# A change to a kernel

A Trainium2 kernel in raw Bass. Each change is traced through the code before it is run; then its result is given, and at the end why.

## The inputs

From the reference program:

~~~python
kernel_name = 'mk_recurrent_d1_jaxref_r4_177763'
_drawn_inputs = setup_inputs
def setup_inputs(seed: int=0):
    np.random.seed(seed)
    _w = jnp.asarray
    def _L0_attn_setup():
        import jax, jax.numpy as jnp
        import numpy as np
        D_INNER = 512
        D_STATE = 16
        DT_RANK = 128
        BATCH = 2
        SEQLEN = 512
        key = jax.random.key(seed)
        ks = jax.random.split(key, 5)
        x = jax.random.normal(ks[0], (BATCH, SEQLEN, D_INNER), dtype=jnp.float32)
        x_proj_w = jax.random.normal(ks[1], (DT_RANK + 2 * D_STATE, D_INNER), dtype=jnp.float32) * (1.0 / np.sqrt(D_INNER))
        dt_proj_w = jax.random.normal(ks[2], (D_INNER, DT_RANK), dtype=jnp.float32) * (1.0 / np.sqrt(DT_RANK))
        dt_proj_b = jax.random.normal(ks[3], (D_INNER,), dtype=jnp.float32) * 0.1
        a_init = jnp.broadcast_to(jnp.arange(1, D_STATE + 1, dtype=jnp.float32)[None, :], (D_INNER, D_STATE))
        A_log = jnp.log(a_init)
        D_param = jnp.ones((D_INNER,), dtype=jnp.float32)
        return {'x': x, 'x_proj_w': x_proj_w, 'dt_proj_w': dt_proj_w, 'dt_proj_b': dt_proj_b, 'A_log': A_log, 'D_param': D_param}
    _L0_attn_in = _L0_attn_setup()
    def _L0_ffn_setup():
        import jax, jax.numpy as jnp
        import numpy as np
        N, S, D = (8, 512, 512)
        O = 512
        E = 8
        K = 2
        key = jax.random.key(seed)
        ks = jax.random.split(key, 5)
        scale_in = 1.0 / np.sqrt(D)
        x = jax.random.normal(ks[0], (N, S, D), dtype=jnp.float32)
        gate_w = jax.random.uniform(ks[1], (D, E), dtype=jnp.float32, minval=-scale_in, maxval=scale_in)
        gate_b = jax.random.uniform(ks[2], (E,), dtype=jnp.float32, minval=-scale_in, maxval=scale_in)
        expert_w = jax.random.uniform(ks[3], (E, D, O), dtype=jnp.float32, minval=-scale_in, maxval=scale_in)
        expert_b = jax.random.uniform(ks[4], (E, O), dtype=jnp.float32, minval=-scale_in, maxval=scale_in)
        return {'x': x, 'gate_w': gate_w, 'gate_b': gate_b, 'expert_w': expert_w, 'expert_b': expert_b}
    _L0_ffn_in = _L0_ffn_setup()
    _d = {'L0_attn_x': _L0_attn_in['x'], 'L0_attn_x_proj_w': _L0_attn_in['x_proj_w'], 'L0_attn_dt_proj_w': _L0_attn_in['dt_proj_w'], 'L0_attn_dt_proj_b': _L0_attn_in['dt_proj_b'], 'L0_attn_A_log': _L0_attn_in['A_log'], 'L0_attn_D_param': _L0_attn_in['D_param'], 'L0_ffn_gate_w': _L0_ffn_in['gate_w'], 'L0_ffn_gate_b': _L0_ffn_in['gate_b'], 'L0_ffn_expert_w': _L0_ffn_in['expert_w'], 'L0_ffn_expert_b': _L0_ffn_in['expert_b']}
    _x0 = _d['L0_attn_x']
    _d['L0_attn_x'] = jax.random.normal(jax.random.fold_in(jax.random.key(seed), 1), (16, 512, 512), dtype=_x0.dtype)
    del _x0
    return _d
def setup_inputs(seed=0):
    import zlib
    import numpy as np
    out = dict(_drawn_inputs(seed))
    spreads = {'L0_attn_D_param': (1.0, 0.2)}
    factors = {}
    for name, (base, spread) in spreads.items():
        noise = np.random.default_rng([zlib.crc32(name.encode()), seed]).standard_normal(out[name].shape)
        drawn = base * np.exp(spread * noise) if base else spread * noise
        out[name] = jnp.asarray(drawn.astype(out[name].dtype))
    for name, factor in factors.items():
        out[name] = (out[name] * factor).astype(out[name].dtype)
    return out
~~~

## The kernel

This version passes the check below. Parts that the changes do not touch are left out, as marked.

~~~python
from contextlib import ExitStack
import concourse.bass as bass
from concourse import mybir
ALU = mybir.AluOpType
ACT = mybir.ActivationFunctionType
F32 = mybir.dt.float32
F32R = mybir.dt.float32r
U32 = mybir.dt.uint32
# ... lines 9 to 28 stand in the diff
    B, T, D = x.shape
    R = dw.shape[0]
    N = alog.shape[2]
    E = gw.shape[1]
    DT, TT = D // P, T // P
    UNITS = DT * N
    NQ = N // QUAD
    GROUPS = E * TT
    ADDS = (E - 1) * TT
    PROJ = R + 2 * N + E
    GROUP_AT = {EXPERTS_FROM + (g * 9) // 5: g for g in range(GROUPS)}
    ctx = ExitStack()
    with ctx:
        def sb(name, shape, dt=F32):
            return ctx.enter_context(nc.sbuf_tensor(name, shape, dt))
        def psum(name, shape):
            return ctx.enter_context(nc.psum_tensor(name, shape, F32))
        def sem(name):
            return ctx.enter_context(nc.semaphore(name))
        w_parts = nc.dram_tensor("w_parts", (E, P, 2 * DT * D), F32, kind="Internal").ap()
        bc_dram = nc.dram_tensor("bc_rows", (B, 2 * N * T), F32, kind="Internal").ap()
        scan_ps = psum("scan_ps", [P, DA_BANKS, T])
        y_ps = psum("y_ps", [P, 2, TT, P])
        exp_ps = psum("exp_ps", [P, 2, D])
        proj_ps = psum("proj_ps", [P, T])
        ident = sb("ident", [P, P])
        xwg_sb = sb("xwg_sb", [P, DT, R + 2 * N + E])
        dw_sb = sb("dw_sb", [P, D])
        db_sb = sb("db_sb", [P, DT])
# ... lines 58 to 64 stand in the diff
        iota = sb("iota", [P, E])
        w_sb = sb("w_sb", [P, 2, 2, DT, D], F32R)
        xn = sb("xn", [P, TT, D])
        stats = sb("stats", [P, TT, 6])
        mv = sb("mv", [P, TT, 2])
# ... lines 70 to 75 stand in the diff
        dun = sb("dun", [P, T])
        bc_row = sb("bc_row", [2 * N, T])
        b_sb = sb("b_sb", [P, N, T])
        c_sb = sb("c_sb", [P, N, T])
        delta = sb("delta", [P, 2, T])
        u_sb = sb("u_sb", [P, 2, T])
        pad = sb("pad", [P, 1])
# ... lines 83 to 89 stand in the diff
        topf = sb("topf", [P, TT, 8])
# ... lines 91 to 98 stand in the diff
        x_in = sem("x_in")
        w_in = [sem("w_in0"), sem("w_in1")]
        b_in = [sem(f"b_in{q}") for q in range(NQ)]
        c_in = [sem(f"c_in{q}") for q in range(NQ)]
# ... lines 103 to 109 left out
        bn_done = sem("bn_done")
        ln_act = sem("ln_act")
        xn_ready = sem("xn_ready")
        proj_done = sem("proj_done")
# ... lines 114 to 122 stand in the diff
        da_ready = sem("da_ready")
        dbx_ready = sem("dbx_ready")
# ... lines 125 to 130 stand in the diff
        eb_step = sem("eb_step")
        w_raw = [sem("w_raw0"), sem("w_raw1")]
        wh_done = sem("wh_done")
        wl_done = sem("wl_done")
        w_kept = [sem("w_kept0"), sem("w_kept1")]
        e_done = sem("e_done")
        e_used = sem("e_used")
        e_added = sem("e_added")
        sig_step = sem("sig_step")
        sig_ready = sem("sig_ready")
        g_ready = sem("g_ready")
        sg_done = sem("sg_done")
        out_sum = sem("out_sum")
        def from_start(count):
            return max(count, 0) if isinstance(count, int) else count
        def is_last(b):
            return isinstance(b, int) and b == B - 1
        def is_first(b):
            return isinstance(b, int) and b == 0
        def step_no(b, name):
            if b is None:
                return LEAD_STEPS.index(name)
            order = [s for s in ORDER if s[0] != "N"] if is_last(b) else ORDER
            return b * len(ORDER) + (len(LEAD_STEPS) + order.index(name))
        def t_copied(b, dt):
            if isinstance(b, int) and b == 0:
                return step_no(None, f"NT{dt}") + 1
# ... lines 158 to 163 stand in the diff
            body(1, 1)
            with eng.Fori(1, B // 2 - 1) as i:
                body(i * 2, 0)
                body(i * 2 + 1, 1)
            body(B - 2, 0)
            body(B - 1, 1)
        @block.sync
        def _(sp):
            def load_x(b):
                sp.dma_start(xn[:], x[bass.ds(b, 1)].rearrange("a (t p) d -> p (a t) d", p=P)).then_inc(x_in, 16)
            def send_bc(b, no):
                sp.wait_ge(proj_used, no + 1)
                sp.dma_start(bc_dram[bass.ds(b, 1), :].rearrange("a (r t) -> (a r) t", t=T),
                             bc_row[:]).then_inc(bc_out, 16)
            def load_bc(b, q, which):
                dst, s, base = (b_sb, b_in, 0) if which == "b" else (c_sb, c_in, N * T)
                src = bc_dram[bass.ds(b, 1), base + q * QUAD * T:base + (q + 1) * QUAD * T]
                src = src.rearrange("a f -> (a f)").partition_broadcast(P)
                sp.dma_start(dst[:, q * QUAD:(q + 1) * QUAD, :].rearrange("p n t -> p (n t)"),
                             src).then_inc(s[q], 16)
            def load_w(e):
                sp.dma_start(w_sb[:, e % 2].rearrange("p h c o -> p (h c o)").bitcast(F32), w_parts[e]).then_inc(w_in[e % 2], 16)
            def load_raw(e):
                for c in range(DT):
                    sp.wait_ge(wl_done, from_start(e * DT + c - 1))
                    sp.dma_start(xo[:, c % 2], ew[e, c * P:(c + 1) * P, :]).then_inc(w_raw[c % 2], 16)
            def keep_parts(e):
                sp.wait_ge(wl_done, (e + 1) * DT)
                sp.dma_start(w_parts[e], w_sb[:, e % 2].rearrange("p h c o -> p (h c o)").bitcast(F32)).then_inc(w_kept[e % 2], 16)
            load_x(0)
            for dst, src in ((xwg_sb[:, :, 0:R + 2 * N], xw.rearrange("(c k) r -> k c r", k=P)), (dw_sb[:], dw),
# ... lines 195 to 198 left out
                sp.dma_start(dst, src).then_inc(w_const, 16)
            sp.wait_ge(proj_done, step_no(None, "NT3") + 1)
            load_x(1)
            send_bc(0, step_no(None, "NS"))
            sp.wait_ge(bc_out, 16)
# ... lines 204 to 206 left out
            def load_xo(b, tt):
                sp.wait_ge(out_st[tt % 2], (b * 2 + tt // 2) * 16)
                sp.dma_start(xo[:, tt % 2], x[bass.ds(b, 1), tt * P:(tt + 1) * P, :].rearrange("a p d -> (a p) d")
                             ).then_inc(xo_in[tt % 2], 16)
            def store(b, tt):
                sp.wait_ge(out_sum, b * TT + tt + 1)
                sp.dma_start(out[bass.ds(b, 1), tt * P:(tt + 1) * P, :].rearrange("a p d -> (a p) d"),
                             xo[:, tt % 2]).then_inc(out_st[tt % 2], 16)
            def batch(b, par):
# ... lines 216 to 220 left out
                else:
                    for tt in range(2):
                        load_xo(b - 1, tt)
                    for e in range(2, E):
                        sp.wait_ge(e_done, b * GROUPS + (e - 1) * TT)
# ... lines 226 to 232 left out
                                store(b - 1, tt)
                        if e == 6 and not is_last(b):
# ... lines 235 to 250 stand in the diff
                    load_x(b + 2)
                send_bc(b + 1, step_no(b, "NS"))
            over_batches(sp, batch)
            for tt in range(2):
                load_xo(B - 1, tt)
            for tt in range(2):
                store(B - 1, tt)
                load_xo(B - 1, tt + 2)
            for tt in range(2, TT):
                store(B - 1, tt)
            for tt in range(2):
                sp.wait_ge(out_st[tt], B * 2 * 16)
        @block.gpsimd
        def _(pool):
            nc.gpsimd.memset(ident[:], 0.0).then_inc(const_p, 1)
# ... lines 266 to 268 left out
            pool.wait_ge(const_p, 2 + E)
            nc.gpsimd.affine_select(out=ident[:], in_=ident[:], compare_op=ALU.not_equal, fill=1.0,
                                    base=0, pattern=[[-1, P]], channel_multiplier=1).then_inc(const_p, 1)
            for half_no in range(2):
                pool.wait_ge(const_p, 3 + E + half_no)
# ... lines 274 to 276 left out
            def dbx_quad(b, j):
                dt, q = j // NQ, j % NQ
                if q == 0:
                    pool.wait_ge(u_ready, b * DT + dt + 1)
                if dt == 0:
                    pool.wait_ge(b_in[q], (b + 1) * 16)
                pool.wait_ge(scanned, from_start((b * DT * NQ + j - 1) * QUAD))
# ... lines 284 to 297 stand in the diff
                    if not is_first(b):
# ... lines 299 to 307 stand in the diff
                add_x(B - 1, tt)
        @block.scalar
        def _(act):
            def ln_root(b):
                act.wait_ge(bn_done, b * 8 + 3)
# ... lines 313 to 318 stand in the diff
                    act.wait_ge(u_ready, b * DT)
                    act.wait_ge(xd_ready, b * DT)
                    act.wait_ge(xl_ready, b * DT)
                nc.scalar.activation(xT[:, dt, :], proj_ps[:], ACT.Copy).then_inc(proj_used, 1)
            def split_x(b, dt):
                act.wait_ge(proj_used, t_copied(b, dt))
                act.wait_ge(e_done, b * GROUPS)
                act.wait_ge(xl_ready, from_start((b - 1) * DT + dt + 1))
                nc.scalar.activation(xh[:, dt, :], xT[:, dt, :], ACT.Copy).then_inc(xh_ready, 1)
            def copy_tok(b, pair, no):
                act.wait_ge(proj_done, no + 1)
                act.wait_ge(half_ready, b)
                nc.scalar.activation(tok[:, 2 * pair:2 * pair + 2, :],
                                     proj_ps[:, 0:2 * PROJ].rearrange("p (t r) -> p t r", r=PROJ),
                                     ACT.Copy).then_inc(proj_used, 1)
            def copy_dun(no):
                act.wait_ge(proj_done, no + 1)
                nc.scalar.activation(dun[:], proj_ps[:], ACT.Copy).then_inc(proj_used, 1)
            def copy_bc(b, no):
                act.wait_ge(proj_done, no + 1)
                act.wait_ge(bc_out, b * 16)
                nc.scalar.activation(bc_row[:], proj_ps[0:2 * N, :], ACT.Copy).then_inc(proj_used, 1)
            def softplus(b, dt, no):
                k = b * DT + dt
                act.wait_ge(proj_done, no + 1)
# ... lines 344 to 352 stand in the diff
                nc.scalar.activation(exp_part, exp_part, ACT.Ln, bias=1.0).then_inc(sp_ready, 1)
            def times_d(b, dt):
                act.wait_ge(proj_used, t_copied(b, dt))
                act.wait_ge(xd_used, b * DT + dt)
                nc.scalar.activation(xD[:], xT[:, dt, :], ACT.Copy,
                                     scale=dpar_sb[:, dt:dt + 1]).then_inc(xd_ready, 1)
            def da_unit(b, par, j):
# ... lines 360 to 373 stand in the diff
                G = b * GROUPS + g
                act.wait_ge(e_done, G + 1)
# ... lines 376 to 407 stand in the diff
                copy_t(0, dt, step_no(None, f"NT{dt}"))
            for pair in range(2):
                copy_tok(0, pair, step_no(None, f"NX{pair}"))
            copy_dun(step_no(None, "NR"))
            copy_bc(0, step_no(None, "NS"))
            softplus(0, 0, step_no(None, "NZ0"))
            act.wait_ge(a_ready, 1)
            def batch(b, par):
                nxt = not is_last(b)
# ... lines 417 to 422 stand in the diff
                        if name[:2] == "NT":
                            copy_t(b + 1, int(name[2]), no)
                        elif name[:2] == "NX":
                            copy_tok(b + 1, int(name[2]), no)
                        elif name == "NR":
                            copy_dun(no)
                        elif name == "NS":
                            copy_bc(b + 1, no)
                        elif name == "NZ0":
                            softplus(b + 1, 0, no)
                        elif name[0] == "Z":
                            softplus(b, int(name[1]), no)
                    if j == 0:
# ... lines 436 to 445 stand in the diff
                    if j == Y_AT and not is_first(b):
                        copy_y(b - 1, DT - 1)
                    if j % N == 12 and j >= N:
                        copy_y(b, j // N - 1)
                    if not is_first(b) and SIG_AT <= j < SIG_AT + 6:
# ... lines 451 to 459 stand in the diff
                    sigmoid(B - 1, pair, part)
        @block.vector
        def _(dve):
            def ln_stats(b, tt):
                dve.wait_ge(x_in, (b + 1) * 16)
                nc.vector.bn_stats(stats[:, tt, :], xn[:, tt, :]).then_inc(bn_done if tt == TT - 1 else bn_part, 1)
            def ln_var(b):
                dve.wait_ge(bn_part, (b + 1) * (TT - 1))
                dve.wait_ge(bn_done, b * 8 + 1)
                nc.vector.memset(pad[:], 0.0)
                for tt in range(TT):
                    last = nc.vector.bn_aggr(mv[:, tt, :], stats[:, tt, :])
                last.then_inc(bn_done, 1)
                dve.wait_ge(bn_done, b * 8 + 2)
                nc.vector.tensor_scalar(vpe[:], mv[:, :, 1], LN_EPS, None, ALU.add).then_inc(bn_done, 1)
            def ln_newton(b):
                dve.wait_ge(ln_act, b * 2 + 2)
                c = b * 8 + 3
                nc.vector.tensor_tensor(newt[:], rstd[:], rstd[:], ALU.mult).then_inc(bn_done, 1)
                dve.wait_ge(bn_done, c + 1)
                nc.vector.tensor_tensor(newt[:], newt[:], vpe[:], ALU.mult).then_inc(bn_done, 1)
                dve.wait_ge(bn_done, c + 2)
                nc.vector.tensor_scalar(newt[:], newt[:], -0.5, 1.5, ALU.mult, ALU.add).then_inc(bn_done, 1)
# ... lines 483 to 503 stand in the diff
            def split_x(b, dt):
                dve.wait_ge(xh_ready, b * DT + dt + 1)
                nc.vector.tensor_tensor(xl[:, dt, :], xT[:, dt, :], xh[:, dt, :].bitcast(F32),
                                        ALU.subtract).then_inc(xl_ready, 1)
            def split_w(e, c):
                dve.wait_ge(w_raw[c % 2], (e * (DT // 2) + c // 2 + 1) * 16)
                if c == 0:
                    dve.wait_ge(e_done, from_start((e - 1) * TT))
                    dve.wait_ge(w_kept[e % 2], e // 2 * 16)
                high = w_sb[:, e % 2, 0, c, :]
                nc.vector.tensor_copy(high, xo[:, c % 2]).then_inc(wh_done, 1)
                dve.wait_ge(wh_done, e * DT + c + 1)
                nc.vector.tensor_tensor(w_sb[:, e % 2, 1, c, :], xo[:, c % 2], high.bitcast(F32),
                                        ALU.subtract).then_inc(wl_done, 1)
            GATE_CHAIN = 5
            def gate(b, par, no):
                dve.wait_ge(proj_used, no + 1)
                c = b * GATE_CHAIN
                nc.vector.tensor_tensor(logit[:], tok[:, :, R + 2 * N:],
                                        gb_sb[:].unsqueeze(1).to_broadcast([P, TT, E]), ALU.add).then_inc(gate_step, 1)
                dve.wait_ge(gate_step, c + 1)
                nc.vector.memset(pad[:], 0.0)
                for tt in range(TT):
                    last = nc.vector.max(top[:, tt, :], logit[:, tt, :])
                last.then_inc(gate_step, 1)
                dve.wait_ge(gate_step, c + 2)
                nc.vector.memset(pad[:], 0.0)
                for tt in range(TT):
                    last = nc.vector.max_index(topi[:, tt, :], top[:, tt, :], logit[:, tt, :])
                last.then_inc(gate_step, 1)
# ... lines 534 to 536 left out
                for tt in range(TT):
                    for s in range(2):
                        last = nc.vector.tensor_scalar(hot[:, s, tt, :], iota[:], topf[:, tt, s:s + 1], 0.5,
                                                       ALU.is_equal, ALU.mult)
                last.then_inc(gate_step, 1)
                dve.wait_ge(gate_step, c + 5)
                dve.wait_ge(e_used, from_start((b - 1) * GROUPS))
                nc.vector.tensor_tensor(half[:, par], hot[:, 0], hot[:, 1], ALU.add).then_inc(half_ready, 1)
            def scan(b, j):
                u = b * UNITS + j
                dve.wait_ge(da_ready, u + 1)
# ... lines 548 to 554 stand in the diff
                u = b * UNITS + j
# ... lines 556 to 580 stand in the diff
            nc.vector.tensor_copy(pick[:], pick_f[:]).then_inc(eb_step, 1)
            nc.vector.memset(eb_sb[:].bitcast(F32), 0.0).then_inc(eb_step, 1)
            dve.wait_ge(eb_step, 2)
            dve.wait_ge(w_const, 9 * 16)
            for lo in (0, 32):
                nc.vector.tensor_copy(eb_sb[lo:lo + E, :], s_sb[lo:lo + E, 0, :]).then_inc(eb_step, 1)
            dve.wait_ge(eb_step, 4)
# ... lines 588 to 594 stand in the diff
                    scan(b, j)
                    if nxt:
                        if j in (15, 16):
                            ln_stats(b + 1, 2 * (j - 15))
                            ln_stats(b + 1, 2 * (j - 15) + 1)
                        if j == 17:
# ... lines 601 to 609 stand in the diff
                        if j == 5:
                            for c in range(DT):
                                split_w(0, c)
                        if j >= 10 and (j - 3) % 7 < DT and (j - 3) // 7 < E:
                            split_w((j - 3) // 7, (j - 3) % 7)
                    name = STEPS.get(j - GATE_LAG)
                    if name == "NX1" and nxt:
# ... lines 617 to 638 stand in the diff
        def _(pe):
            def bank_free(no):
                pe.wait_ge(proj_used, no)
# ... lines 642 to 649 stand in the diff
                last.then_inc(proj_done, 1)
            def x_proj_gate(pair, no):
                bank_free(no)
                for tt in (2 * pair, 2 * pair + 1):
                    for c in range(DT):
                        last = nc.tensor.matmul(proj_ps[:, (tt % 2) * PROJ:(tt % 2 + 1) * PROJ],
                                                xT[:, c, tt * P:(tt + 1) * P], xwg_sb[:, c, :],
                                                start=(c == 0), stop=(c == DT - 1))
                last.then_inc(proj_done, 1)
            def turn_tok(lo, hi, no):
                bank_free(no)
                for tt in range(TT):
                    last = nc.tensor.matmul(proj_ps[0:hi - lo, tt * P:(tt + 1) * P], tok[:, tt, lo:hi],
                                            ident[:], start=True, stop=True, is_transpose=True)
                last.then_inc(proj_done, 1)
            def dt_proj(dt, no):
                bank_free(no)
                nc.tensor.matmul(proj_ps[:], dw_sb[:, dt * P:(dt + 1) * P], dun[:],
                                 start=True, stop=True).then_inc(proj_done, 1)
            def expert(b, g):
                e, tt = g // TT, g % TT
                if g == 0:
                    pe.wait_ge(xl_ready, (b + 1) * DT)
                if tt == 0 and is_first(b):
# ... lines 674 to 680 stand in the diff
                    high, low = xh[:, c, tt * P:(tt + 1) * P], xl[:, c, tt * P:(tt + 1) * P]
                    nc.tensor.matmul(dst, high, w_high[:, c, :], start=(c == 0), stop=False)
                    nc.tensor.matmul(dst, high, w_low[:, c, :], start=False, stop=False)
                    nc.tensor.matmul(dst, low, w_high[:, c, :], start=False, stop=False)
                nc.tensor.matmul(dst, pick[:, e:e + 1].to_broadcast([EB_ROWS, P]), eb_sb[:],
                                 start=False, stop=True).then_inc(e_done, 1)
            def add_y(b, j):
                dt, n = j // N, j % N
                k = b * DT + dt
# ... lines 690 to 699 stand in the diff
                    pe.wait_ge(xd_ready, k + 1)
                    for tt in range(TT):
                        last = nc.tensor.matmul(y[:, tt, :], xD[:, tt * P:(tt + 1) * P], ident[:],
# ... lines 703 to 708 stand in the diff
                elif name[:2] == "NX":
                    x_proj_gate(int(name[2]), no)
                elif name == "NR":
                    turn_tok(0, R, no)
                elif name == "NS":
                    turn_tok(R, R + 2 * N, no)
                elif name == "NZ0":
                    dt_proj(0, no)
            pe.wait_ge(const_p, 5 + E)
# ... lines 718 to 722 left out
            def batch(b, par):
                for j in range(UNITS):
                    name = STEPS.get(j)
                    if name and name[0] == "N":
                        if not is_last(b):
                            steps_for(name, b + 1, step_no(b, name))
                    elif name:
# ... lines 730 to 737 stand in the diff
    import numpy as np
    import concourse.bacc as bacc
# ... lines 740 to 746 left out
    arrays = {
        "x": lay(L0_attn_x),
        "xw": lay(np.asarray(L0_attn_x_proj_w).T),
        "dw": lay(np.asarray(L0_attn_dt_proj_w).T),
# ... lines 751 to 753 left out
        "gw": lay(L0_ffn_gate_w),
        "gb": lay(np.asarray(L0_ffn_gate_b).reshape(1, -1)),
# ... lines 756 to 762 stand in the diff
    build(nc, *args, out)
    r = run_bass_kernel_spmd(nc, [{f"in_{n}": a for n, a in arrays.items()}], core_ids=[0])
    return r.results[0]["out"]
~~~

## The check

Each version is built for the chip and then run in the instruction-level simulator with its race detector on. The run must end, and the outputs must be finite and agree with the reference within bounds. A version can fail by a data race, a semaphore race, a deadlock, NaN or inf, wrong values, a read of memory that it has not written, or a refusal by the build. The simulator fills memory that was never written with NaN and refuses most reads of bytes that still belong to an earlier tile. The race detector takes semaphore waits and drains, with what follows from them, as order. Queue order serves between TensorE's matmuls and transposes, except in the row-tile case below; on another engine it does not order a compute instruction's write after an earlier compute instruction's read, whatever the distance. It also counts as data races, when nothing orders them, two engines on one PSUM bank and 32-partition quadrant, reads included; two matmuls from different row tiles of one tiling mode into one bank and quadrant; and two Pool instructions in which different Q7 cores both read or both write the same 16 partitions, the cores being counted from each operand's start partition. A wait on an engine's compute instruction covers its earlier compute instructions. Most reads of SBUF or PSUM bytes last written under another tensor's name are refused, padding included.

## Change 1, to the kernel above

~~~diff
--- before.py
+++ after.py
@@ -9,20 +9,23 @@
 P = 128
 LN_EPS = 1e-5
 DA_BANKS = 3
-P_SLOTS = 6
+D_SLOTS = 4
 QUAD = 4
-STEPS = {2: "Z1", 18: "Z2", 34: "Z3", 38: "NT0", 40: "NT1", 42: "NT2", 44: "NT3", 45: "NX0", 47: "NX1",
+STEPS = {2: "Z1", 18: "Z2", 31: "Z3", 38: "NT0", 40: "NT1", 42: "NT2", 44: "NT3", 45: "NX0", 47: "NX1",
          49: "NR", 50: "NS", 52: "NZ0"}
 ACT_LAG = 7
+RELU_LAG = 6
+ADD_LAG = 5
 DVE_LAG = 6
 XD_AT = 11
-XD_ADD_AT = 2
+XD_ADD_AT = 1
 GATE_LAG = 6
-EXPERTS_FROM = 4
-Y_AT = 7
-SIG_AT = 7
+EXPERTS_FROM = 5
+Y_AT = 12
+SIG_AT = 4
 G_AT = 2
-TIMES_G_AT = (10, 11, 12, 14)
+ADD_X_AT = (5, 6, 8, 9)
+TIMES_G_AT = (14, 15, 16, 17)
 LEAD_STEPS = ["NT0", "NT1", "NT2", "NT3", "NX0", "NX1", "NR", "NS", "NZ0"]
 ORDER = list(STEPS.values())
 def build(nc, x, xw, dw, db, alog, dpar, gw, gb, ew, eb, out):
@@ -58,7 +61,7 @@
         a_sb = sb("a_sb", [P, DT, N])
         dpar_sb = sb("dpar_sb", [P, DT])
         gb_sb = sb("gb_sb", [P, E])
-        EB_ROWS = 32 + E
+        EB_ROWS = P
         eb_sb = sb("eb_sb", [EB_ROWS, D], F32R)
         pick_f = sb("pick_f", [EB_ROWS, E])
         pick = sb("pick", [EB_ROWS, E], F32R)
@@ -70,6 +73,7 @@
         vpe = sb("vpe", [P, TT])
         rstd = sb("rstd", [P, TT])
         newt = sb("newt", [P, TT])
+        shift = sb("shift", [P, TT])
         xT = sb("xT", [P, DT, T])
         xh = sb("xh", [P, DT, T], F32R)
         xl = sb("xl", [P, DT, T], F32R)
@@ -83,7 +87,9 @@
         xD = sb("xD", [P, T])
         tok = sb("tok", [P, TT, R + 2 * N + E])
         dbx = sb("dbx", [P, 2, QUAD, T])
-        p_sb = sb("p_sb", [P, P_SLOTS, T])
+        p_sb = sb("p_sb", [P, D_SLOTS, T])
+        h_sb = sb("h_sb", [P, 2, 2, T])
+        pp_sb = sb("pp_sb", [P, 2, 2, T])
         logit = sb("logit", [P, TT, E])
         top = sb("top", [P, TT, 8])
         topi = sb("topi", [P, TT, 8], U32)
@@ -91,8 +97,7 @@
         hot = sb("hot", [P, 2, TT, E])
         half = sb("half", [P, 2, TT, E])
         acc = sb("acc", [P, TT, D])
-        relu = sb("relu", [P, 2, D])
-        sig = relu
+        sig = sb("sig", [P, TT, D])
         s_sb = sb("s_sb", [P, TT, D])
         xo = sb("xo", [P, 2, D])
         w_const = sem("w_const")
@@ -114,9 +119,9 @@
         proj_used = sem("proj_used")
         sp_step = sem("sp_step")
         sp_ready = sem("sp_ready")
+        sp_max = sem("sp_max")
         xd_ready = sem("xd_ready")
         xd_used = sem("xd_used")
-        delta_ready = sem("delta_ready")
         u_ready = sem("u_ready")
         gate_step = sem("gate_step")
         half_ready = sem("half_ready")
@@ -125,6 +130,8 @@
         scanned = sem("scanned")
         p_ready = sem("p_ready")
         p_used = sem("p_used")
+        pp_ready = sem("pp_ready")
+        pp_used = sem("pp_used")
         y_used = sem("y_used")
         xh_ready = sem("xh_ready")
         xl_ready = sem("xl_ready")
@@ -158,6 +165,12 @@
             return step_no(b - 1, f"NT{dt}") + 1
         def back(j, ring):
             return ring if j >= ring else j + UNITS - max(i for i in range(UNITS) if i % ring == j)
+        def on_dve(j):
+            return j % QUAD < 2
+        def dve_no(b, j):
+            return b * (UNITS // 2) + (j // QUAD) * 2 + j % QUAD
+        def quad_no(b, q):
+            return b * (UNITS // QUAD) + q
         block = ctx.enter_context(nc.Block())
         def over_batches(eng, body):
             body(0, 0)
@@ -235,16 +248,27 @@
                             more_input(b)
                 if not is_last(b):
                     sp.wait_ge(bc_out, (b + 2) * 16)
-                    for q in range(NQ):
-                        sp.wait_ge(dbx_ready, b * DT * NQ + (DT - 1) * NQ + q + 1)
-                        load_bc(b + 1, q, "b")
-                        sp.wait_ge(p_ready, b * UNITS + (DT - 1) * N + (q + 1) * QUAD)
-                        load_bc(b + 1, q, "c")
-                    for e in range(2):
-                        sp.wait_ge(e_done, (b + 1) * GROUPS - (1 - e) * TT)
-                        if is_first(b):
-                            sp.wait_ge(w_kept[e], E // 2 * 16)
-                        load_w(e)
+                    next_b(b, 0)
+                    next_b(b, 1)
+                    next_w(b, 0)
+                    next_b(b, 2)
+                    next_c(b, 0)
+                    next_b(b, 3)
+                    next_w(b, 1)
+                    next_c(b, 1)
+                    next_c(b, 2)
+                    next_c(b, 3)
+            def next_b(b, q):
+                sp.wait_ge(dbx_ready, b * DT * NQ + (DT - 1) * NQ + q + 1)
+                load_bc(b + 1, q, "b")
+            def next_c(b, q):
+                sp.wait_ge(pp_ready, quad_no(b, (DT - 1) * NQ + q) + 1)
+                load_bc(b + 1, q, "c")
+            def next_w(b, e):
+                sp.wait_ge(e_done, (b + 1) * GROUPS - (1 - e) * TT)
+                if is_first(b):
+                    sp.wait_ge(w_kept[e], E // 2 * 16)
+                load_w(e)
             def more_input(b):
                 if not (isinstance(b, int) and b == B - 2):
                     sp.wait_ge(proj_done, step_no(b, "NT3") + 1)
@@ -284,14 +308,24 @@
                 nc.gpsimd.tensor_tensor(dbx[:, j % 2], b_sb[:, q * QUAD:(q + 1) * QUAD, :],
                                         u_sb[:, dt % 2, :].unsqueeze(1).to_broadcast([P, QUAD, T]),
                                         ALU.mult).then_inc(dbx_ready, 1)
+            def times_c_pair(b, q):
+                no = quad_no(b, q)
+                if q < NQ:
+                    pool.wait_ge(c_in[q], (b + 1) * 16)
+                pool.wait_ge(scanned, (no + 1) * QUAD)
+                pool.wait_ge(p_ready, dve_no(b, q * QUAD + 1) + 1)
+                pool.wait_ge(pp_used, from_start(no - 1))
+                n = (q % NQ) * QUAD + 2
+                nc.gpsimd.tensor_tensor(pp_sb[:, q % 2], h_sb[:, q % 2], c_sb[:, n:n + 2, :],
+                                        ALU.mult).then_inc(pp_ready, 1)
             def gate_value(b, tt):
                 if tt % 2 == 0:
                     pool.wait_ge(sig_ready, b * 2 + tt // 2 + 1)
-                nc.gpsimd.tensor_tensor(acc[:, tt], acc[:, tt], sig[:, tt % 2], ALU.mult).then_inc(g_ready, 1)
+                nc.gpsimd.tensor_tensor(sig[:, tt], acc[:, tt], sig[:, tt], ALU.mult).then_inc(g_ready, 1)
             def add_x(b, tt):
                 pool.wait_ge(sg_done, b * TT + tt + 1)
                 pool.wait_ge(xo_in[tt % 2], (b * 2 + tt // 2 + 1) * 16)
-                nc.gpsimd.tensor_tensor(xo[:, tt % 2], xo[:, tt % 2], s_sb[:, tt], ALU.add).then_inc(out_sum, 1)
+                nc.gpsimd.tensor_tensor(xo[:, tt % 2], xo[:, tt % 2], sig[:, tt], ALU.add).then_inc(out_sum, 1)
             def batch(b, par):
                 for j in range(DT * NQ):
                     dbx_quad(b, j)
@@ -299,9 +333,16 @@
                         if j in (G_AT, G_AT + 1):
                             gate_value(b - 1, 2 * (j - G_AT))
                             gate_value(b - 1, 2 * (j - G_AT) + 1)
-                        if G_AT + 2 <= j < G_AT + 2 + TT:
-                            add_x(b - 1, j - G_AT - 2)
+                    if j >= 2:
+                        times_c_pair(b, j - 2)
+                    elif not is_first(b):
+                        times_c_pair(b - 1, j - 2 + DT * NQ)
+                    if not is_first(b):
+                        if j in ADD_X_AT:
+                            add_x(b - 1, ADD_X_AT.index(j))
             over_batches(pool, batch)
+            for q in (DT * NQ - 2, DT * NQ - 1):
+                times_c_pair(B - 1, q)
             for tt in range(TT):
                 gate_value(B - 1, tt)
             for tt in range(TT):
@@ -313,6 +354,10 @@
                 nc.scalar.activation(rstd[:], vpe[:], ACT.Ln).then_inc(ln_act, 1)
                 act.wait_ge(ln_act, b * 2 + 1)
                 nc.scalar.activation(rstd[:], rstd[:], ACT.Exp, scale=-0.5).then_inc(ln_act, 1)
+            def ln_apply(b, tt):
+                act.wait_ge(bn_done, (b + 1) * 8)
+                nc.scalar.activation(xn[:, tt, :], xn[:, tt, :], ACT.Identity, scale=rstd[:, tt:tt + 1],
+                                     bias=shift[:, tt:tt + 1]).then_inc(xn_ready, 1)
             def copy_t(b, dt, no):
                 act.wait_ge(proj_done, no + 1)
                 if dt == 0:
@@ -344,9 +389,9 @@
                 act.wait_ge(da_ready, from_start((k - 1) * N))
                 act.wait_ge(dbx_ready, from_start((k - 1) * NQ))
                 bias = db_sb[:, dt:dt + 1]
-                exp_part, max_part = u_sb[:, dt % 2, :], delta[:, dt % 2, :]
+                exp_part = u_sb[:, dt % 2, :]
                 nc.scalar.activation(exp_part, proj_ps[:], ACT.Abs, bias=bias).then_inc(sp_step, 1)
-                nc.scalar.activation(max_part, proj_ps[:], ACT.Relu, bias=bias).then_inc(proj_used, 1)
+                nc.scalar.activation(proj_ps[:], proj_ps[:], ACT.Relu, bias=bias).then_inc(sp_max, 1)
                 act.wait_ge(sp_step, k * 2 + 1)
                 nc.scalar.activation(exp_part, exp_part, ACT.Exp, scale=-1.0).then_inc(sp_step, 1)
                 act.wait_ge(sp_step, k * 2 + 2)
@@ -360,14 +405,20 @@
                 dt, n = j // N, j % N
                 u = b * UNITS + j
                 if n == 0:
-                    act.wait_ge(delta_ready, b * DT + dt + 1)
-                act.wait_ge(p_ready, from_start(u - back(j, DA_BANKS) + 1))
+                    act.wait_ge(u_ready, b * DT + dt + 1)
+                r = back(j, DA_BANKS)
+                before, of = (j - r, b) if j >= r else (j - r + UNITS, b - 1)
+                if on_dve(before):
+                    act.wait_ge(p_ready, from_start(dve_no(of, before) + 1))
+                else:
+                    act.wait_ge(scanned, from_start(u - r + 1))
                 nc.scalar.activation(scan_ps[:, j % DA_BANKS, :], delta[:, dt % 2, :], ACT.Exp,
                                      scale=a_sb[:, dt, n:n + 1]).then_inc(da_ready, 1)
             def copy_y(b, dt):
                 k = b * DT + dt
-                act.wait_ge(p_used, (k + 1) * N)
-                act.wait_ge(out_sum, b * TT)
+                act.wait_ge(p_used, (k + 1) * (N // 2))
+                act.wait_ge(pp_used, (k + 1) * NQ)
+                act.wait_ge(sg_done, b * TT)
                 nc.scalar.activation(s_sb[:, :, dt * P:(dt + 1) * P], y_ps[:, dt % 2], ACT.Copy).then_inc(y_used, 1)
             def expert_relu(b, par, g):
                 e, tt = g // TT, g % TT
@@ -376,32 +427,32 @@
                 if g == 0:
                     act.wait_ge(half_ready, b + 1)
                 if e == 0:
-                    act.wait_ge(sg_done, from_start((b - 1) * TT + tt + 1))
+                    act.wait_ge(g_ready, from_start((b - 1) * TT + tt + 1))
                     dst = acc[:, tt]
                 else:
-                    a = b * ADDS + g - TT
-                    act.wait_ge(e_added, from_start(a - 1))
-                    act.wait_ge(g_ready, b * TT)
-                    dst = relu[:, g % 2]
+                    dst = exp_ps[:, g % 2]
                 nc.scalar.activation(dst, exp_ps[:, g % 2], ACT.Relu,
                                      scale=half[:, par, tt, e:e + 1]).then_inc(e_used, 1)
             def sigmoid(b, pair, part):
                 c = (b * 2 + pair) * 2
                 src = acc[:, 2 * pair:2 * pair + 2]
+                part_of = sig[:, 2 * pair:2 * pair + 2]
                 if part == 0:
                     act.wait_ge(e_added, (b + 1) * ADDS)
-                    act.wait_ge(g_ready, b * TT + 2 * pair)
-                    nc.scalar.activation(sig[:], src, ACT.Exp, scale=-1.0).then_inc(sig_step, 1)
+                    act.wait_ge(out_sum, b * TT)
+                    nc.scalar.activation(part_of, src, ACT.Exp, scale=-1.0).then_inc(sig_step, 1)
                 if part == 1:
                     act.wait_ge(sig_step, c + 1)
-                    nc.scalar.activation(sig[:], sig[:], ACT.Ln, bias=1.0).then_inc(sig_step, 1)
+                    nc.scalar.activation(part_of, part_of, ACT.Ln, bias=1.0).then_inc(sig_step, 1)
                 if part == 2:
                     act.wait_ge(sig_step, c + 2)
-                    nc.scalar.activation(sig[:], sig[:], ACT.Exp, scale=-1.0).then_inc(sig_ready, 1)
+                    nc.scalar.activation(part_of, part_of, ACT.Exp, scale=-1.0).then_inc(sig_ready, 1)
             act.add_instruction(mybir.InstLoadActFuncSet(
                 name=nc.get_next_instruction_name(), act_func_set_id=6,
                 engine=mybir.EngineType.Activation))
             ln_root(0)
+            for tt in range(TT):
+                ln_apply(0, tt)
             act.wait_ge(w_const, 9 * 16)
             nc.scalar.activation(a_sb[:], a_sb[:], ACT.Exp).then_inc(a_exp, 1)
             for dt in range(DT):
@@ -417,6 +468,9 @@
                 for j in range(UNITS):
                     if j == 20 and nxt:
                         ln_root(b + 1)
+                    if j in (26, 28) and nxt:
+                        ln_apply(b + 1, j - 26)
+                        ln_apply(b + 1, j - 25)
                     name = STEPS.get(j - ACT_LAG + 1)
                     if name and (nxt or name[0] != "N"):
                         no = step_no(b, name)
@@ -436,10 +490,10 @@
                         times_d(b, 0)
                     if j % N == XD_AT and j // N < DT - 1:
                         times_d(b, j // N + 1)
-                    if j - ACT_LAG in GROUP_AT:
-                        expert_relu(b, par, GROUP_AT[j - ACT_LAG])
-                    if j - ACT_LAG + UNITS in GROUP_AT and not is_first(b):
-                        expert_relu(b - 1, 1 - par, GROUP_AT[j - ACT_LAG + UNITS])
+                    if j - RELU_LAG in GROUP_AT:
+                        expert_relu(b, par, GROUP_AT[j - RELU_LAG])
+                    if j - RELU_LAG + UNITS in GROUP_AT and not is_first(b):
+                        expert_relu(b - 1, 1 - par, GROUP_AT[j - RELU_LAG + UNITS])
                     if j == 2:
                         for dt in range(DT):
                             split_x(b, dt)
@@ -451,9 +505,9 @@
                         sigmoid(b - 1, (j - SIG_AT) // 3, (j - SIG_AT) % 3)
                     da_unit(b, par, j)
             over_batches(act, batch)
-            for j in range(ACT_LAG):
-                if j - ACT_LAG + UNITS in GROUP_AT:
-                    expert_relu(B - 1, 1, GROUP_AT[j - ACT_LAG + UNITS])
+            for j in range(RELU_LAG):
+                if j - RELU_LAG + UNITS in GROUP_AT:
+                    expert_relu(B - 1, 1, GROUP_AT[j - RELU_LAG + UNITS])
             copy_y(B - 1, DT - 1)
             for pair in range(2):
                 for part in range(3):
@@ -483,21 +537,17 @@
                 dve.wait_ge(bn_done, c + 3)
                 nc.vector.tensor_tensor(rstd[:], rstd[:], newt[:], ALU.mult).then_inc(bn_done, 1)
                 dve.wait_ge(bn_done, c + 4)
-            def ln_apply(b, tt):
-                inst = nc.vector.tensor_scalar(xn[:, tt, :], xn[:, tt, :], mv[:, tt, 0:1], rstd[:, tt:tt + 1],
-                                               ALU.subtract, ALU.mult)
-                if tt == TT - 1:
-                    inst.then_inc(bn_done, 1)
-                else:
-                    inst.then_inc(xn_ready, 1)
-            def delta_u(b, dt):
+                nc.vector.scalar_tensor_tensor(shift[:], mv[:, :, 0], -1.0, rstd[:], ALU.mult,
+                                               ALU.mult).then_inc(bn_done, 1)
+            def delta_u(b, dt, no):
                 k = b * DT + dt
                 dve.wait_ge(sp_ready, k + 1)
                 dve.wait_ge(proj_used, t_copied(b, dt))
                 dve.wait_ge(da_ready, from_start((k - 1) * N))
-                nc.vector.tensor_tensor(delta[:, dt % 2, :], delta[:, dt % 2, :], u_sb[:, dt % 2, :],
-                                        ALU.add).then_inc(delta_ready, 1)
-                dve.wait_ge(delta_ready, k + 1)
+                dve.wait_ge(sp_max, k + 1)
+                nc.vector.tensor_tensor(delta[:, dt % 2, :], proj_ps[:], u_sb[:, dt % 2, :],
+                                        ALU.add).then_inc(proj_used, 1)
+                dve.wait_ge(proj_used, no + 1)
                 dve.wait_ge(dbx_ready, from_start((k - 1) * NQ))
                 nc.vector.tensor_tensor(u_sb[:, dt % 2, :], delta[:, dt % 2, :], xT[:, dt, :],
                                         ALU.mult).then_inc(u_ready, 1)
@@ -548,7 +598,12 @@
                 if j % QUAD == 0:
                     dve.wait_ge(dbx_ready, b * DT * NQ + j // QUAD + 1)
                 bank = scan_ps[:, j % DA_BANKS, :]
-                nc.vector.tensor_tensor_scan(bank, bank, dbx[:, (j // QUAD) % 2, j % QUAD, :], 0.0,
+                state = bank
+                if not on_dve(j):
+                    no = quad_no(b, j // QUAD)
+                    dve.wait_ge(pp_ready, from_start(no - 1))
+                    state = h_sb[:, (j // QUAD) % 2, j % QUAD - 2, :]
+                nc.vector.tensor_tensor_scan(state, bank, dbx[:, (j // QUAD) % 2, j % QUAD, :], 0.0,
                                              ALU.mult, ALU.add).then_inc(scanned, 1)
             def times_c(b, j):
                 dt, n = j // N, j % N
@@ -556,25 +611,25 @@
                 dve.wait_ge(scanned, u + 1)
                 if dt == 0 and n % QUAD == 0:
                     dve.wait_ge(c_in[n // QUAD], (b + 1) * 16)
-                dve.wait_ge(p_used, from_start(u - back(j, P_SLOTS) + 1))
-                nc.vector.tensor_tensor(p_sb[:, j % P_SLOTS, :], scan_ps[:, j % DA_BANKS, :], c_sb[:, n, :],
+                no = dve_no(b, j)
+                slot = dve_no(0, j) % D_SLOTS
+                dve.wait_ge(p_used, from_start(no - D_SLOTS + 1))
+                nc.vector.tensor_tensor(p_sb[:, slot, :], scan_ps[:, j % DA_BANKS, :], c_sb[:, n, :],
                                         ALU.mult).then_inc(p_ready, 1)
             def expert_add(b, g):
                 tt = g % TT
                 a = b * ADDS + g - TT
                 dve.wait_ge(e_used, b * GROUPS + g + 1)
                 dve.wait_ge(e_added, from_start(a - TT + 1))
-                nc.vector.tensor_tensor(acc[:, tt], acc[:, tt], relu[:, g % 2], ALU.add).then_inc(e_added, 1)
+                nc.vector.tensor_tensor(acc[:, tt], acc[:, tt], exp_ps[:, g % 2], ALU.add).then_inc(e_added, 1)
             def times_g(b, tt):
                 dve.wait_ge(y_used, (b + 1) * DT)
                 dve.wait_ge(g_ready, b * TT + tt + 1)
-                nc.vector.tensor_tensor(s_sb[:, tt], s_sb[:, tt], acc[:, tt], ALU.mult).then_inc(sg_done, 1)
+                nc.vector.tensor_tensor(sig[:, tt], s_sb[:, tt], sig[:, tt], ALU.mult).then_inc(sg_done, 1)
             for tt in range(TT):
                 ln_stats(0, tt)
             ln_var(0)
             ln_newton(0)
-            for tt in range(TT):
-                ln_apply(0, tt)
             dve.wait_ge(a_exp, 1)
             nc.vector.tensor_scalar(a_sb[:], a_sb[:], -1.0, None, ALU.mult).then_inc(a_ready, 1)
             dve.wait_ge(const_p, 5 + E)
@@ -588,7 +643,7 @@
             nc.vector.tensor_tensor(eb_sb[32:32 + E, :], s_sb[32:32 + E, 0, :], eb_sb[32:32 + E, :].bitcast(F32),
                                     ALU.subtract).then_inc(eb_step, 1)
             gate(0, 0, step_no(None, "NX1"))
-            delta_u(0, 0)
+            delta_u(0, 0, step_no(None, "NZ0"))
             def batch(b, par):
                 nxt = not is_last(b)
                 for j in range(UNITS):
@@ -601,9 +656,6 @@
                             ln_var(b + 1)
                         if j == 21:
                             ln_newton(b + 1)
-                        if j in (22, 24):
-                            ln_apply(b + 1, j - 22)
-                            ln_apply(b + 1, j - 21)
                     if j in (1, 2, 3, 4):
                         split_x(b, j - 1)
                     if is_first(b):
@@ -617,22 +669,21 @@
                         gate(b + 1, 1 - par, step_no(b, name))
                     name = STEPS.get(j - DVE_LAG)
                     if name and name[0] == "Z":
-                        delta_u(b, int(name[1]))
+                        delta_u(b, int(name[1]), step_no(b, name))
                     if name == "NZ0" and nxt:
-                        delta_u(b + 1, 0)
-                    if j - DVE_LAG + UNITS in GROUP_AT and not is_first(b):
-                        expert_add(b - 1, GROUP_AT[j - DVE_LAG + UNITS])
-                    if j - DVE_LAG in GROUP_AT and GROUP_AT[j - DVE_LAG] >= TT:
-                        expert_add(b, GROUP_AT[j - DVE_LAG])
+                        delta_u(b + 1, 0, step_no(b, name))
+                    if j - ADD_LAG + UNITS in GROUP_AT and not is_first(b):
+                        expert_add(b - 1, GROUP_AT[j - ADD_LAG + UNITS])
+                    if j - ADD_LAG in GROUP_AT and GROUP_AT[j - ADD_LAG] >= TT:
+                        expert_add(b, GROUP_AT[j - ADD_LAG])
                     if not is_first(b) and j in TIMES_G_AT:
                         times_g(b - 1, TIMES_G_AT.index(j))
-                    if j >= 1:
+                    if j >= 1 and on_dve(j - 1):
                         times_c(b, j - 1)
-                times_c(b, UNITS - 1)
             over_batches(dve, batch)
-            for j in range(DVE_LAG):
-                if j - DVE_LAG + UNITS in GROUP_AT:
-                    expert_add(B - 1, GROUP_AT[j - DVE_LAG + UNITS])
+            for j in range(ADD_LAG):
+                if j - ADD_LAG + UNITS in GROUP_AT:
+                    expert_add(B - 1, GROUP_AT[j - ADD_LAG + UNITS])
             for tt in range(TT):
                 times_g(B - 1, tt)
         @block.tensor
@@ -642,8 +693,7 @@
             def turn_x(b, dt, no):
                 bank_free(no)
                 if dt == 0:
-                    pe.wait_ge(bn_done, (b + 1) * 8)
-                    pe.wait_ge(xn_ready, (b + 1) * (TT - 1))
+                    pe.wait_ge(xn_ready, (b + 1) * TT)
                 for tt in range(TT):
                     last = nc.tensor.matmul(proj_ps[:, tt * P:(tt + 1) * P], xn[:, tt, dt * P:(dt + 1) * P],
                                             ident[:], start=True, stop=True, is_transpose=True)
@@ -674,7 +724,11 @@
                     pe.wait_ge(wl_done, (e + 1) * DT)
                 elif tt == 0:
                     pe.wait_ge(w_in[e % 2], ((b - 1) * (E // 2) + e // 2 + 1) * 16)
-                pe.wait_ge(e_used, from_start(b * GROUPS + g - 1))
+                old, of = (g - 2, b) if g >= 2 else (g - 2 + GROUPS, b - 1)
+                if old < TT:
+                    pe.wait_ge(e_used, of * GROUPS + old + 1)
+                else:
+                    pe.wait_ge(e_added, from_start(of * ADDS + old - TT + 1))
                 dst = exp_ps[:, g % 2]
                 w_high, w_low = w_sb[:, e % 2, 0], w_sb[:, e % 2, 1]
                 for c in range(DT):
@@ -690,10 +744,11 @@
                 y = y_ps[:, dt % 2]
                 if n == 0:
                     pe.wait_ge(y_used, from_start(k - 1))
-                pe.wait_ge(p_ready, b * UNITS + j + 1)
+                pe.wait_ge(p_ready, dve_no(b, j) + 1)
+                slot = dve_no(0, j) % D_SLOTS
                 for tt in range(TT):
-                    last = nc.tensor.matmul(y[:, tt, :], p_sb[:, j % P_SLOTS, tt * P:(tt + 1) * P], ident[:],
-                                            start=(n == 0 and tt == 0), stop=(n == N - 1), is_transpose=True,
+                    last = nc.tensor.matmul(y[:, tt, :], p_sb[:, slot, tt * P:(tt + 1) * P], ident[:],
+                                            start=(n == 0 and tt == 0), stop=False, is_transpose=True,
                                             skip_group_check=True)
                 last.then_inc(p_used, 1)
                 if n == XD_ADD_AT:
@@ -703,6 +758,15 @@
                                                 start=False, stop=False, is_transpose=True,
                                                 skip_group_check=True)
                     last.then_inc(xd_used, 1)
+            def add_y_pair(b, q):
+                y = y_ps[:, (q // NQ) % 2]
+                pe.wait_ge(pp_ready, quad_no(b, q) + 1)
+                for i in range(2):
+                    for tt in range(TT):
+                        last = nc.tensor.matmul(y[:, tt, :], pp_sb[:, q % 2, i, tt * P:(tt + 1) * P], ident[:],
+                                                start=False, stop=(q % NQ == NQ - 1 and i == 1), is_transpose=True,
+                                                skip_group_check=True)
+                last.then_inc(pp_used, 1)
             def steps_for(name, b, no):
                 if name[:2] == "NT":
                     turn_x(b, int(name[2]), no)
@@ -730,8 +794,17 @@
                         dt_proj(int(name[1]), step_no(b, name))
                     if j in GROUP_AT:
                         expert(b, GROUP_AT[j])
-                    add_y(b, j)
+                    if on_dve(j):
+                        add_y(b, j)
+                    if j % QUAD == 2:
+                        q = j // QUAD - 2
+                        if q >= 0:
+                            add_y_pair(b, q)
+                        elif not is_first(b):
+                            add_y_pair(b - 1, q + DT * NQ)
             over_batches(pe, batch)
+            for q in (DT * NQ - 2, DT * NQ - 1):
+                add_y_pair(B - 1, q)
 _SHAPES = {"out": (16, 512, 512)}
 def kernel(L0_attn_x, L0_attn_x_proj_w, L0_attn_dt_proj_w, L0_attn_dt_proj_b, L0_attn_A_log, L0_attn_D_param,
            L0_ffn_gate_w, L0_ffn_gate_b, L0_ffn_expert_w, L0_ffn_expert_b):
@@ -756,7 +829,7 @@
         "ew": lay(L0_ffn_expert_w),
         "eb": lay(L0_ffn_expert_b),
     }
-    nc = bacc.Bacc("TRN2", target_bir_lowering=False, num_devices=1)
+    nc = bacc.Bacc("TRN2", target_bir_lowering=False, num_devices=1, dynamic_dma_scratch_size=1024)
     args = [nc.dram_tensor(f"in_{n}", a.shape, mb.dt.from_np(a.dtype), kind="ExternalInput").ap()
             for n, a in arrays.items()]
     out = nc.dram_tensor("out", _SHAPES["out"], mb.dt.float32, kind="ExternalOutput").ap()
~~~

### Trace

1. Hunks in order.
- Constants: `P_SLOTS` becomes `D_SLOTS = 4`; Z3 moves to 31; `RELU_LAG` and `ADD_LAG` are new; `EXPERTS_FROM` and several `*_AT` constants change.
- Buffers: `EB_ROWS = P`; `shift`, `h_sb`, `pp_sb` and a full `sig` are new; `relu` goes and `p_sb` shrinks.
- Semaphores: `sp_max`, `pp_ready`, `pp_used` in; `delta_ready` out. Helpers `on_dve`, `dve_no`, `quad_no`.
- SP: next-batch loads are reordered, with c loads on `pp_ready`.
- Pool: `times_c_pair` is new; `gate_value` and `add_x` use `sig`.
- ACT: `ln_apply` arrives; softplus puts its Relu in `proj_ps`; `da_unit`, `copy_y`, `expert_relu` (into `exp_ps`) and `sigmoid` change.
- DVE: `shift`; `delta_u` reads `proj_ps` and increments `proj_used`; odd pairs scan into `h_sb`; `times_c` halves; `expert_add` reads `exp_ps`; `times_g` writes `sig`.
- PE: `xn_ready` wait, `exp_ps` waits, `add_y` halved, `add_y_pair`. The builder takes a 1024-byte scratch.

2. Space, in bytes per partition. b_sb, c_sb, w_sb: 98304. xn, xT, xh, xl: 32768, making 131072. s_sb, acc, sig: 155648. dbx 16384: 172032. p_sb, h_sb, pp_sb at 8192 each: 196608. xo, delta, u_sb: 208896. dw, eb, xD, dun, bc_row: 219136. xwg and tok at 4·168·4 = 2688 each: 224512. ident: 225024. The small tensors come to about 1700, hence about 226.7 thousand. The partition has 229376, less 1024 is 228352. It fits by about 1.6 KB, provided the scratch argument is what reserves those bytes.

3. LayerNorm. Is the `bn_done` count still 8 a batch? Stats 1, aggr 2, vpe 3, Newton 4 to 7, `shift` 8. The wait `bn_done, c + 4` stands before `shift` reads `rstd`. ACT's `act.wait_ge(bn_done, (b + 1) * 8)` covers both scalars. The next `ln_root` rewrites `rstd` behind `bn_done`, whose stats wait on `x_in`, whose load waits on NT3, and NT0 waits on `xn_ready` at (b+1)·4. That chain also orders ACT's own earlier reads of `rstd`.

4. Softplus, the moved Relu. The lines now run, on ACT:
`nc.scalar.activation(exp_part, proj_ps[:], ACT.Abs, bias=bias).then_inc(sp_step, 1)`
`nc.scalar.activation(proj_ps[:], proj_ps[:], ACT.Relu, bias=bias).then_inc(sp_max, 1)`
`act.wait_ge(sp_step, k * 2 + 1)`.
Abs reads all 512 columns of `proj_ps`; Relu writes the same 512 columns. Formerly Relu wrote `max_part` in `delta`, so both only read the bank. Is anything between them? For k = 0, the waits before Abs are on `proj_done`, `da_ready` and `dbx_ready`; the diff shows Abs and Relu adjacent. The wait for Abs, `sp_step` at 1, comes after Relu. For a middle trip, k = 5, the wait is for 11, again after Relu; for the last, k = 63, for 127, the same. The Relu therefore writes bytes that an earlier ACT instruction reads, with neither a wait nor a drain between. The Trainium skill's ScalarE queue is strict FIFO, which gives issue order, and back-to-back ACTIVATEs are said to overlap by about 93 ns. The check states that on engines other than TensorE queue order does not order a write after an earlier read. This pair is unordered on every call, starting with the lead-in `softplus(0, 0, ...)`.

5. The consumer side of that bank. DVE waits `sp_ready` and `sp_max, k + 1`, reads `proj_ps` and increments `proj_used`. PE's `bank_free` waits on it, so no matmul overwrites early. `proj_used` now has two incrementing engines; may a wait be met by the wrong one? Step no+1's matmul waits for `proj_used` at no+1 and its copy waits on `proj_done`, so the increments are serial. `dve.wait_ge(proj_used, no + 1)` then also covers the reads of `u_sb` before `u_sb` is rewritten.

6. Scan units. j = 0, 1 stay in the bank and go through `times_c`; j = 2, 3 write `h_sb[:, 0, 0:2]`. ACT unit 3 reuses bank 0 and waits `p_ready` ≥ 1; unit 5 reuses bank 2 and waits `scanned` ≥ 3. For unit 0 of batch 1, `back(0, 3)`: the largest i below 64 divisible by 3 is 63, giving r = 1 and before = 63, on `scanned` 64. `h_sb` reuse at quad 2 waits `pp_ready` ≥ 1, quad 0 done. `pp_sb` at quad 2 waits `pp_used` ≥ 1. `p_sb` slot for no = 4 waits `p_used` ≥ 1. All closed by their own lines.

7. `y_ps`. Does a pair land before its bank is started? Quad 0 is added at j = 10, after n = 0's start. Quads 2 and 3 land at 18 and 22, after the other bank starts; consecutive dts use different 2 KiB banks. `copy_y` waits `p_used` (k+1)·8 and `pp_used` (k+1)·4, both full counts.

8. Experts. Group g reuses bank g % 2: `old < TT` waits `e_used`, the others wait `e_added`, the DVE read. ACT's in-place Relu there is a single instruction, and the preceding DVE reader is ordered through PE's wait and `e_done`. `acc` is rewritten behind `g_ready`, after Pool's read; `sig` behind `out_sum`, after `add_x`.

9. Deadlock. DVE at iteration j adds the group of j−5, whose relu ACT issues at j+1. ACT there has passed da_unit(j), which needs only unit j−3, multiplied at DVE iteration j−2. PE at 38 needs `delta_u` for Z3 at DVE 37, which is reachable. No cycle turns up. The rows of `pick_f` are set in lines left out.

10. Weighing. Step 4 is certain in order and occurs in the very first softplus; nothing else printed fails. In-order execution would give right values, so the fault is one of ordering rather than arithmetic. The forecast is a data race on `proj_ps` between the Abs read and the Relu write on ScalarE.

Verdict before the run: it fails with a data race (chance of passing: 8 in 100).

### Result

The version passed the check. It also gave the right result on a Trainium2 chip.

## Why change 1 passed

A near version deadlocked:

~~~text
DeadlockException: Deadlock detected!
simulate(): machine quiescent with 49 timeline(s) still parked — deadlock:
  core 0 I-203: parked on SemWait { wait: SyncWait { sync_type: semaphore, id: 158, ant_name: Some("out_sum"), wait_mode: sem_ge_imm, wait_value: Some(4), wait_reg: None }, receive_overhead_ns: 0 }
  core 0 I-2393: parked on SemWait { wait: SyncWait { sync_type: semaphore, id: 158, ant_name: Some("out_sum"), wait_mode: sem_ge_imm, wait_value: Some(4), wait_reg: None }, receive_overhead_ns: 8 }
[cut]
~~~

From that version to this one:

~~~diff
--- before.py
+++ after.py
@@ -25,4 +25,5 @@
 SIG_AT = 4
 G_AT = 2
+ADD_X_AT = (5, 6, 8, 9)
 TIMES_G_AT = (14, 15, 16, 17)
 LEAD_STEPS = ["NT0", "NT1", "NT2", "NT3", "NX0", "NX1", "NR", "NS", "NZ0"]
@@ -325,5 +326,5 @@
                 pool.wait_ge(sg_done, b * TT + tt + 1)
                 pool.wait_ge(xo_in[tt % 2], (b * 2 + tt // 2 + 1) * 16)
-                nc.gpsimd.tensor_tensor(xo[:, tt % 2], xo[:, tt % 2], s_sb[:, tt], ALU.add).then_inc(out_sum, 1)
+                nc.gpsimd.tensor_tensor(xo[:, tt % 2], xo[:, tt % 2], sig[:, tt], ALU.add).then_inc(out_sum, 1)
             def batch(b, par):
                 for j in range(DT * NQ):
@@ -338,6 +339,6 @@
                         times_c_pair(b - 1, j - 2 + DT * NQ)
                     if not is_first(b):
-                        if G_AT + 3 <= j < G_AT + 3 + TT:
-                            add_x(b - 1, j - G_AT - 3)
+                        if j in ADD_X_AT:
+                            add_x(b - 1, ADD_X_AT.index(j))
             over_batches(pool, batch)
             for q in (DT * NQ - 2, DT * NQ - 1):
@@ -418,5 +419,5 @@
                 act.wait_ge(p_used, (k + 1) * (N // 2))
                 act.wait_ge(pp_used, (k + 1) * NQ)
-                act.wait_ge(out_sum, b * TT)
+                act.wait_ge(sg_done, b * TT)
                 nc.scalar.activation(s_sb[:, :, dt * P:(dt + 1) * P], y_ps[:, dt % 2], ACT.Copy).then_inc(y_used, 1)
             def expert_relu(b, par, g):
@@ -439,5 +440,5 @@
                 if part == 0:
                     act.wait_ge(e_added, (b + 1) * ADDS)
-                    act.wait_ge(sg_done, b * TT)
+                    act.wait_ge(out_sum, b * TT)
                     nc.scalar.activation(part_of, src, ACT.Exp, scale=-1.0).then_inc(sig_step, 1)
                 if part == 1:
@@ -625,5 +626,5 @@
                 dve.wait_ge(y_used, (b + 1) * DT)
                 dve.wait_ge(g_ready, b * TT + tt + 1)
-                nc.vector.tensor_tensor(s_sb[:, tt], s_sb[:, tt], sig[:, tt], ALU.mult).then_inc(sg_done, 1)
+                nc.vector.tensor_tensor(sig[:, tt], s_sb[:, tt], sig[:, tt], ALU.mult).then_inc(sg_done, 1)
             for tt in range(TT):
                 ln_stats(0, tt)
~~~

The riskiest spot is `copy_y`. `act.wait_ge(sg_done, b * TT)` keeps it right: `times_g` is now the last reader of `s_sb` and writes `sig`, so four `sg_done` increments, issued by DVE at j = 14 to 17, free `s_sb` without waiting for Pool's `add_x`; of Pool's work `times_g` itself waits only for `gate_value`, through `g_ready`.

The near version waited `out_sum`, since `add_x` still read `s_sb`. Its message parks on `out_sum` at 4, which fits `copy_y(1, 0)` and `store(0, 3)` (likely).

The printed code closes a cycle:
- `add_x(0, 3)` at Pool quad 8 follows pair 6, which needs `pp_used` 21.
- That is `add_y_pair(1, 4)` at PE j = 26, queued after `expert(1, 12)`.
- The expert waits for group 10's `e_added`, from DVE j = 28, after `scan(1, 28)`.
- That scan needs ACT's `da_unit` 28, issued after `copy_y(1, 0)`.

The rule, from the code, is that each queue runs in order and a wait must not depend on work behind it. `sig`'s reuse is guarded by `out_sum` in `sigmoid`, a batch later.

The Abs/Relu pair has no printed wait between its read and write. The run reported no race there and does not show why.

The trace in hindsight. Step 4's "This pair is unordered on every call" did not lead to the report that was forecast. It found the missing wait correctly and applied the stated queue-order rule, but the detector accepted the pair, and the chip result was right. It rested on the check's sentence about queue order, having itself noted that the Trainium skill calls ScalarE strict FIFO. Both instructions walk the same 512 columns in the same order, but the skill does not promise this write-after-read order. Step 10's forecast of a race on `proj_ps` was false for the same reason.

Step 7 quoted `copy_y`'s `p_used` and `pp_used` waits and omitted `act.wait_ge(sg_done, b * TT)`. Step 9 then said `da_unit(j)` "needs only unit j−3", leaving out that queued `copy_y` stands ahead of it at j = 28. Its conclusion held, but following `out_sum` or `sg_done` through Pool, PE, DVE and ACT would have shown the real risk. Step 8 did name the `out_sum` guard on `sig`.

To carry over. When a change moves a buffer's last reader to another engine, recheck which semaphore frees the buffer, and trace that wait through every queue until it reaches work issued before the waiter. A ScalarE instruction that itself reads, and overwrites in place, exactly the columns an earlier ScalarE instruction read was not reported here, so a forecast of a race for such a pair deserves less certainty than for a cross-engine race.
